# A change to a kernel

A Trainium2 kernel in raw Bass. Each change is traced through the code before it is run; then its result is given, and at the end why.

## The inputs

From the reference program:

~~~python
kernel_name = 'mk_adj_resnorm_d2_adj_r2_90cfc2'
~~~

The reference program's inputs, by name, type and shape:

~~~text
x: float32 [4096, 128]
adj: float32 [4096, 4096]
L0_gnn_x2: float32 [4096, 128]
L0_gnn_eps1: float32 [1]
L0_gnn_eps2: float32 [1]
L0_gnn_W1: float32 [3, 128, 128]
L0_gnn_b1: float32 [3, 128]
L0_gnn_W2: float32 [3, 128, 128]
L0_gnn_b2: float32 [3, 128]
L0_gnn_Wm: float32 [128, 256]
L0_gnn_bm: float32 [128]
L1_gnn_gcn_w: float32 [128, 128]
L1_gnn_gcn_b: float32 [128]
L1_gnn_ln_g: float32 [128]
L1_gnn_ln_b: float32 [128]
L1_gnn_w_in: float32 [128, 512]
L1_gnn_conv_w: float32 [256, 4]
L1_gnn_conv_b: float32 [256]
L1_gnn_w_xp: float32 [256, 40]
L1_gnn_w_dt: float32 [8, 256]
L1_gnn_b_dt: float32 [256]
L1_gnn_A_log: float32 [256, 16]
L1_gnn_D_skip: float32 [256]
L1_gnn_w_out: float32 [256, 128]
~~~

## The kernel

This version passes the check below. Parts that the changes do not touch are left out, as marked.

~~~python
from contextlib import ExitStack
import concourse.bass as bass
from concourse import mybir
F32 = mybir.dt.float32
F32R = mybir.dt.float32r
ALU = mybir.AluOpType
ACT = mybir.ActivationFunctionType
P = 128
N = 4096
D = 128
TILE = 512
TILES = N // TILE
KB = N // P
CH = 4
CHUNKS = KB // CH
CHC = CH * TILE
# ... lines 17 to 19 left out
LAYERS = 3
DI = 256
H = 2
S = 16
R = 8
TAPS = 4
EPS = 1e-5
# ... lines 27 to 43 stand in the diff
              conv_b, w_xp, w_dt, b_dt, A_log, D_skip, w_out, out):
    POOL_B = POOL
    ctx = ExitStack()
    with ctx:
        def sem(name):
            return ctx.enter_context(nc.semaphore(name))
        def sb(name, shape, dt=F32, stack=ctx):
            return stack.enter_context(nc.sbuf_tensor(name, shape, dt))
        adjT = nc.dram_tensor("adjT", ((TILES - 1) * CHUNKS * P, CHC), F32, kind="Internal").ap()
        b_dram = nc.dram_tensor("b_dram", (2 * S, TILE), F32, kind="Internal").ap()
        mid = nc.dram_tensor("mid", (N, D), F32, kind="Internal").ap()
# ... lines 55 to 92 left out
        state = sb("state", [P, S, H])
# ... lines 94 to 101 left out
        at = [sb(f"at{k}", [P, CH, TILE], F32, A) for k in range(2)]
# ... lines 103 to 111 left out
        B = ExitStack()
        NADJ = 4
        adjc = [sb(f"adjc{k}", [P, CH, TILE], F32, B) for k in range(NADJ)]
        sel = sb("sel", [P, 2 * S], F32R, B)
        w_dth = sb("w_dth", [P, DI], F32R, B)
        w_dtl = sb("w_dtl", [P, DI], F32R, B)
        axT = sb("axT", [P, TILE], F32, B)
        gT = sb("gT", [P, TILE], F32, B)
        hn = sb("hn", [P, RG, D], F32, B)
        hT = sb("hT", [P, TAPS - 1 + TILE], F32, B)
        u = [sb(f"u{k}", [P, H, TILE], F32, B) for k in range(2)]
        sz = [sb(f"sz{k}", [P, RG, DI], F32, B) for k in range(2)]
        sp_a = sb("sp_a", [P, H, TILE], F32, B)
        sp_r = sb("sp_r", [P, H, TILE], F32, B)
        dt_ = [sb(f"dt{k}", [P, H, TILE], F32, B) for k in range(2)]
        dtu = [sb(f"dtu{k}", [P, H, TILE], F32, B) for k in range(2)]
        bc = [sb(f"bc{k}", [P, TILE], F32R, B) for k in range(2)]
        NDA, NPR, NHS = 4, 4, 4
        LAG = 4
        dA = [sb(f"dA{k}", [P, H, 1 + TILE], F32, B) for k in range(NDA)]
        dBuV = [sb(f"dBuV{k}", [P, H, 1 + TILE], F32, B) for k in range(2)]
        dBuP = [sb(f"dBuP{k}", [P, H, 1 + TILE], F32, B) for k in range(2)]
        hs = [sb(f"hs{k}", [P, H, 1 + TILE], F32, B) for k in range(NHS)]
        pr = [sb(f"pr{k}", [P, H, TILE], F32, B) for k in range(NPR)]
        skip = sb("skip", [P, H, TILE], F32, B)
        yg = sb("yg", [P, RG, DI], F32, B)
        y = sb("y", [P, H, TILE], F32, B)
        b_sb = [sb(f"b_sb{k}", [P, 2, TILE], F32, B) for k in range(2)]
        b_rows = sb("b_rows", [S, TILE], F32, B)
        o_n = sb("o_n", [P, RG, D], F32, B)
        B.close()
        yT = ctx.enter_context(nc.psum_tensor("yT", [P, 2 * TILE], F32))
        turned0 = at + adjc + at
        bank = [yT[:, 0:TILE], yT[:, TILE:]]
        bank += [ctx.enter_context(nc.psum_tensor(f"bank{i}", [P, TILE], F32)) for i in range(2, 8)]
        acc = [bank[0], bank[1]]
        lay = [bank[2], bank[3]]
        mrg = bank[4][:, :].rearrange("p (g d) -> p g d", g=RG)
        accB, M0, M1 = bank[7], bank[2], bank[3]
        O = bank[4][:, :].rearrange("p (g d) -> p g d", g=RG)
        last_out = (O, bank[5][:, :].rearrange('p (g d) -> p g d', g=RG))
# ... lines 153 to 188 left out
        bcdt_product, bcdt_high, bcdt_low = sem("bcdt_product"), sem("bcdt_high"), sem("bcdt_low")
        dt_product = sem("dt_product")
        sp_abs_relu = sem("sp_abs_relu")
        sp_exp, sp_one_plus, sp_log = sem("sp_exp"), sem("sp_one_plus"), sem("sp_log")
        sp_error, sp_corrected, dt_ready = sem("sp_error"), sem("sp_corrected"), sem("dt_ready")
        dtu_ready = sem("dtu_ready")
# ... lines 195 to 201 stand in the diff
        C_multiplied, summed = sem("C_multiplied"), sem("summed")
        skip_ready, y_turned, y_ready = sem("skip_ready"), sem("y_turned"), sem("y_ready")
        y_gated, projected = sem("y_gated"), sem("projected")
        last_summed = sem("last_summed")
        last_gated, last_projected = sem("last_gated"), sem("last_projected")
        o_mean, o_squares, o_var_eps, o_inv_dev = sem("o_mean"), sem("o_squares"), sem("o_var_eps"), sem("o_inv_dev")
        o_stats, o_mean_var = sem("o_stats"), sem("o_mean_var")
        o_mean_scaled, o_normed = sem("o_mean_scaled"), sem("o_normed")
        out_stored = sem("out_stored")
        last_stored = [sem(f"last_stored{k}") for k in range(2)]
        zeroed, selectors_ready, w_dt_parts = sem("zeroed"), sem("selectors_ready"), sem("w_dt_parts")
        WLOADS = 32
        XB = KB // XP
        def nB(n):
# ... lines 216 to 226 stand in the diff
            return (nB(n) + NPB * par) % 2
        def dBu(n, par):
# ... lines 229 to 241 stand in the diff
            if isinstance(it, int) and it <= 0:
                wait(eng, chunk_low, c + 1 if it == 0 else 0)
            elif c == 0:
                eng.wait_ge(low_by_pool, it)
            else:
                eng.wait_ge(chunk_low, (CHUNKS - 1) * it + c + 1)
# ... lines 248 to 255 left out
        def load_x(eng, src, k, part):
            tiles = slice(XB // CH * part, XB // CH * (part + 1))
            eng.dma_start(xs[k][:, XB * part:XB * (part + 1), :].rearrange("p (t m) d -> p t (m d)", m=CH),
                          src.rearrange("(t p m) d -> p t (m d)", p=P, m=CH)[:, tiles]).then_inc(x_in[2 * part + k], 16)
        @block.sync
        def _(sp):
# ... lines 262 to 267 left out
            def stage_a(it, store):
                for c in range(CHUNKS):
# ... lines 270 to 274 left out
                    load_rows(sp, (0, 1), 0 if isinstance(after, int) and after == TILES else after, (c + NROWS) % CHUNKS)
# ... lines 276 to 289 left out
            def load_adj(a, chunks):
                for c in chunks:
                    if isinstance(a, int) and a == 1 and c < NADJ:
                        sp.wait_ge(chunk_multiplied, CHUNKS * TILES + c + 3)
                    wait(sp, adjT_multiplied, CHUNKS * (a - 1) + c - NADJ + 1)
                    sp.dma_start(adjc[c % NADJ][:, :, :].rearrange("p m t -> p (m t)"),
                                 adjT[bass.ds(((a - 1) * CHUNKS + c) * P, P), :]).then_inc(adjT_in[c % NADJ], 16)
            def load_res(b, par):
                wait(sp, projected, b - 1)
# ... lines 299 to 326 left out
        def _(pool):
# ... lines 328 to 331 left out
            def load(dst, src):
# ... lines 333 to 343 left out
            for k, b in enumerate((b1, b2)):
                for l in range(LAYERS):
                    load(bias_sb[:, k, l:l + 1], b[l].rearrange("(p o) -> p o", o=1))
            load(eps_sb[:, 0:1], eps1.partition_broadcast(P))
            load(eps_sb[:, 1:2], eps2.partition_broadcast(P))
# ... lines 349 to 351 left out
            load(gcn_b_sb[:, :], gcn_b.rearrange("(p o) -> p o", o=1))
            load(ln_g_sb[:, :], ln_g.rearrange("(p o) -> p o", o=1))
            load(ln_b_sb[:, :], ln_b.rearrange("(p o) -> p o", o=1))
            for h in range(H):
                for dst, src in ((conv_b_sb, conv_b), (b_dt_sb, b_dt), (D_sb, D_skip)):
                    load(dst[:, h:h + 1], src.rearrange("(h p o) -> h p o", h=H, o=1)[h])
            pool.wait_ge(chunk_turned, 2)
            load_x(pool, x2, 1, 2)
            load(conv_w_sb[:, :, :], conv_w.rearrange("(h p) k -> p h k", h=H))
            for at_ in (2 * S, 6 * S):
                load(w_dt_sb[at_:at_ + R, :], w_dt)
            load(A_sb[:, :, :], A_log.rearrange("(h p) s -> p h s", h=H))
# ... lines 364 to 373 left out
            load(w_nat[:, 0:LAYERS, :], W1.rearrange("l o d -> o l d"))
            load(w_nat[:, LAYERS:2 * LAYERS, :], W2.rearrange("l o d -> o l d"))
            load(w_nat[:, 2 * LAYERS:, :].rearrange("p k d -> p (k d)"), Wm)
            load(w_in_sb[:, :], w_in)
            load(gcn_w_sb[:, :], gcn_w)
            load(bm_sb[:, :], bm.partition_broadcast(P))
            load(w_out_sb[:, :, :], w_out.rearrange("(h p) d -> p h d", h=H))
            v = w_xp.rearrange("(h p) j -> p h j", h=H)
            for half in range(2):
                load(w_xp_sb[:, :, 4 * S * half:4 * S * half + 2 * S], v[:, :, R:])
                load(w_xp_sb[:, :, 4 * S * half + 2 * S:4 * S * half + 2 * S + R], v[:, :, 0:R])
            assert len(loads) == WLOADS, len(loads)
# ... lines 386 to 389 left out
            def norm(it):
# ... lines 391 to 393 left out
                nc.gpsimd.tensor_tensor(nb[:, :], mr[:, :], rs[:, :], ALU.mult).then_inc(a_mean_scaled, 1)
# ... lines 395 to 398 left out
                pool.dma_start(xm[:, bass.ds(it * CH, CH), :].rearrange("p m d -> p (m d)"),
                               mid[bass.ds(it * TILE, TILE), :].rearrange("(p m) d -> p (m d)", m=CH)).then_inc(x1_in, 16)
# ... lines 401 to 418 left out
            nc.gpsimd.memset(state[:, :, :], 0.0).then_inc(zeroed, 1)
# ... lines 420 to 423 left out
            def front_rs(a):
# ... lines 425 to 427 left out
                nc.gpsimd.tensor_tensor(nb[:, :], mr[:, :], rs[:, :], ALU.mult).then_inc(f_mean_scaled, 1)
            def tail_rs(b):
                pool.wait_ge(o_var_eps, b + 1)
                nc.gpsimd.tensor_tensor(rs2[:, :], ve2[:, :], neg_half[:, :], ALU.pow).then_inc(o_inv_dev, 1)
                pool.wait_ge(o_inv_dev, b + 1)
                nc.gpsimd.tensor_tensor(nb2[:, :], mr2[:, :], rs2[:, :], ALU.mult).then_inc(o_mean_scaled, 1)
# ... lines 434 to 445 stand in the diff
                    if tail and n == AT['pool_tail_rs']:
# ... lines 447 to 459 stand in the diff
            front_rs(0)
            stage_a_over(pool)
            for a in dA:
                nc.gpsimd.memset(a[:, :, 0:1], 0.0).then_inc(zeroed, 1)
            window(0, 0, False, True)
            window(1, 1, True, True)
# ... lines 466 to 472 left out
        def _(act):
# ... lines 474 to 482 left out
            def hi(it, c):
                n = CHUNKS * it + c
                act.wait_ge(chunk_turned, n + 1)
                wait(act, chunk_multiplied, n - 1)
# ... lines 487 to 498 left out
            def norm_apply(it):
                act.wait_ge(a_mean_scaled, it + 1)
                wait(act, x1_stored, 16 * it)
# ... lines 502 to 504 left out
            def stage_a(it, mlp, norm):
                for c in range(CHUNKS):
# ... lines 507 to 513 left out
                    load_rows(act, (2, 3), 0 if isinstance(after, int) and after == TILES else after, (c + NROWS) % CHUNKS)
# ... lines 515 to 527 left out
            for h in range(H):
                for k in range(TAPS):
                    nc.scalar.activation(w_nat[:, TAPS * h + k, :], bank[7][:, P * h:P * h + P], ACT.Copy,
# ... lines 531 to 543 left out
            nc.scalar.activation(A_sb[:, :, :], A_sb[:, :, :], ACT.Exp).then_inc(small_prep, 1)
# ... lines 545 to 554 left out
            def front_ax(a):
                act.wait_ge(ax1_summed, a + 1)
                wait(act, gcn_product, a)
# ... lines 558 to 574 left out
            def front_hn(a):
                act.wait_ge(f_mean_scaled, a + 1)
                wait(act, h_turned, a)
# ... lines 578 to 580 left out
            def front_hT(a):
                act.wait_ge(h_turned, a + 1)
                wait(act, z_product, H * a)
                nc.scalar.activation(hT[:, 0:TAPS - 1], hT[:, TILE:TILE + TAPS - 1], ACT.Copy).then_inc(history_kept, 1)
                act.wait_ge(history_kept, a + 1)
                nc.scalar.activation(hT[:, TAPS - 1:], M1[:, :], ACT.Identity, bias=ln_b_sb[:, :], scale=ln_g_sb[:, :])\
# ... lines 587 to 590 left out
            def front_u(a, par):
                wait(act, y_gated, a - 1)
                for h, m in enumerate((M0, M1)):
                    act.wait_ge(conv_summed, H * a + h + 1)
                    nc.scalar.activation(u[par][:, h, :], m[:, :], ACT.Silu, bias=conv_b_sb[:, h:h + 1]).then_inc(u_ready, 1)
            def front_gate(a, par):
                for h, m in enumerate((M0, M1)):
# ... lines 598 to 601 left out
            def front_bc(a, par, m=M0):
                act.wait_ge(bcdt_product, a + 1)
                wait(act, C_spread, S * (a - 1))
# ... lines 605 to 607 left out
                act.dma_start(b_dram[S * par:S * par + S, :], b_rows[:, :]).then_inc(b_stored, 16)
            def front_sp(a, par, step, ms=(M1, M0)):
                if step == 0:
                    act.wait_ge(dt_product, H * (a + 1))
                    wait(act, dt_ready, a)
# ... lines 613 to 615 left out
                else:
                    act.wait_ge(sp_abs_relu, 4 * a + 4)
                    nc.scalar.activation(sp_a[:, :, :], sp_a[:, :, :], ACT.Exp, scale=-1.0).then_inc(sp_exp, 1)
                    act.wait_ge(sp_exp, a + 1)
                    nc.scalar.activation(dtu[par][:, :, :], sp_a[:, :, :], ACT.Identity, bias=1.0).then_inc(sp_one_plus, 1)
                    act.wait_ge(sp_one_plus, a + 1)
                    nc.scalar.activation(dt_[par][:, :, :], dtu[par][:, :, :], ACT.Ln).then_inc(sp_log, 1)
            def skip_term(b, par):
                wait(act, summed, S * (b - 1) + 1)
                for h in range(H):
                    nc.scalar.activation(skip[:, h, :], u[par][:, h, :], ACT.Copy, scale=D_sb[:, h:h + 1])\
                        .then_inc(skip_ready, 1)
            def tail_copy(b):
                for h in range(H):
                    act.wait_ge(y_turned, H * b + h + 1)
# ... lines 631 to 653 stand in the diff
                    if k < 0:
                        act.wait_ge(scanned, S * LAST + k + 1)
                        nc.scalar.activation(state[:, k % S, :], hs[k % NHS][:, :, TILE], ACT.Copy)\
                            .then_inc(state_kept, 1)
                    if n == 0:
                        act.wait_ge(dt_ready, LAST + 1)
                    elif n == 1:
                        act.wait_ge(C_multiplied, S * LAST)
                    else:
                        act.wait_ge(scanned, S * LAST + n - 1)
# ... lines 664 to 671 stand in the diff
                        tail_copy(LAST - 1)
                    if n == AT['act_ts']:
                        tail_stats(LAST - 1)
                    if n == AT['act_tail']:
                        tail_norm(LAST - 1)
            def window(b, par, tail, front):
                for n in range(S):
                    k = n - LAG
                    if k >= 0 or tail:
                        act.wait_ge(scanned, S * b + k + 1)
                        nc.scalar.activation(state[:, k % S, :], hs[k % NHS][:, :, TILE], ACT.Copy)\
                            .then_inc(state_kept, 1)
                    if n < S:
# ... lines 685 to 703 stand in the diff
                        if n == AT['act_g']:
                            front_relu(b + 1)
                        if n == AT['act_fs']:
                            front_stats(b + 1)
                        if n == AT['act_hn']:
                            front_hn(b + 1)
                        if n == AT['act_hT']:
                            front_hT(b + 1)
                        if n == AT['act_silu']:
                            front_silu(b + 1, 1 - par)
                        if n == AT['act_bc']:
                            front_bc(b + 1, 1 - par)
                        if n == AT['act_sp']:
                            front_sp(b + 1, 1 - par, 0)
                        if n == AT['act_exp']:
# ... lines 719 to 726 stand in the diff
                        tail_copy(b - 1)
                    if tail and n == AT['act_ts']:
                        tail_stats(b - 1)
                    if tail and n == AT['act_tail']:
                        tail_norm(b - 1)
            def tail_stats(b):
                act.wait_ge(projected, b + 1)
                wait(act, o_mean_scaled, b)
                wait(act, out_stored, 16 * b)
                for q in range(RG):
                    nc.scalar.activation(o_n[:, q, :], O[:, q, :], ACT.Identity, scale=-1.0 / D, accum_out=mr2[:, q:q + 1])\
                        .then_inc(o_mean, 1)
                act.wait_ge(o_mean, RG * (b + 1))
                for q in range(RG):
                    nc.scalar.activation(o_n[:, q, :], O[:, q, :], ACT.Square, bias=mr2[:, q:q + 1],
# ... lines 742 to 744 left out
            def tail_norm(b):
                act.wait_ge(o_mean_scaled, b + 1)
                wait(act, out_stored, 16 * b)
# ... lines 748 to 753 left out
            front_hT(0)
            act.preload_act_table_set("silu_and_others")
            stage_a_over(act)
            front_u(0, 0)
            front_bc(0, 0, bank[6])
            front_gate(0, 0)
# ... lines 760 to 765 stand in the diff
                window(2 * i + 2, 0, True, True)
                window(2 * i + 3, 1, True, True)
            window(6, 0, True, True)
            window_last()
            for j in range(2):
                act.wait_ge(y_turned, H * (TILES - 1) + j + 1)
                if j == 0:
                    act.wait_ge(projected, TILES - 1)
                nc.scalar.activation(y[:, :, TILE // 2 * j:TILE // 2 * (j + 1)], bank[j][:, :].rearrange("p (h t) -> p h t", h=H),
# ... lines 775 to 781 left out
        def _(dve):
# ... lines 783 to 788 left out
            def transpose(it, c):
                n = CHUNKS * it + c
                dve.wait_ge(rows_in[c % NROWS], 16 * Q * (CHUNKS // NROWS * it + c // NROWS + 1))
                if isinstance(it, int) and it == TILES and c >= 2:
                    dve.wait_ge(chunk_multiplied, CHUNKS * TILES + (c - 5 if c > 5 else 0))
                else:
                    wait_low(dve, it, c - 2)
                    if not (isinstance(it, int) and it == 0):
                        dve.wait_ge(chunk_stored[c % 2], 16 * (CHUNKS // 2 * (it - 1) + c // 2 + 1))
                half = GROUPS // 2
                for j in range(2):
                    src = rows[c % NROWS][:, half * j:half * j + half, :]
                    into = turned0[c] if isinstance(it, int) and it == TILES else at[c % 2]
# ... lines 802 to 805 left out
            def lo(it, c):
                n = CHUNKS * it + c
                dve.wait_ge(chunk_high, n + 1)
                wait(dve, chunk_multiplied, n - 1)
                nc.vector.tensor_tensor(al[c % 2][:, :], at[c % 2][:, :, :].rearrange("p m t -> p (m t)"),
                                        ah[c % 2][:, :], ALU.subtract).then_inc(chunk_low, 1)
            def norm_stats(it):
                last_one = isinstance(it, int) and it == TILES - 1
                dve.wait_ge(stacks_merged, it + 1)
                wait(dve, x1_normed, RG * it)
                nc.vector.tensor_tensor(ysum[:, :, :], mrg, bm_sb[:, :].unsqueeze(1).to_broadcast([P, RG, D]), ALU.add)\
# ... lines 817 to 822 left out
                nc.vector.tensor_tensor(ysum[:, :, :], ysum[:, :, :], res[1 if last_one else 0][:, :, :], ALU.add).then_inc(x_added, 1)
# ... lines 824 to 833 left out
                nc.vector.tensor_scalar(mr[:, :], mv[:, :, 0], -1.0, 0.0, ALU.mult, ALU.add)
                nc.vector.tensor_scalar(ve[:, :], mv[:, :, 1], EPS, 0.0, ALU.add, ALU.add).then_inc(a_var_eps, 1)
            def stage_a(it, mlp, norm):
                for c in range(CHUNKS):
# ... lines 838 to 844 left out
                    elif c == 0 and mlp:
# ... lines 846 to 848 left out
                    if isinstance(it, int) and it == 1 and c == 0:
# ... lines 850 to 852 left out
            def weights_kept():
                for k in range(2):
                    dve.wait_ge(weights_turned, 4 * (k + 1))
                    nc.vector.tensor_copy(w_T[:, 4 * k:4 * k + 4, :].rearrange("p a b -> p (a b)"), bank[5 + k][:, :])\
# ... lines 857 to 866 left out
            for h in range(H):
                dve.wait_ge(w_taps_turned, TAPS * (h + 1))
                nc.vector.tensor_copy(w_cv_sb[:, h, :, :].rearrange("p a b -> p (a b)"), bank[5 + h][:, :]).then_inc(w_taps_ready, 1)
# ... lines 870 to 876 left out
            def front_g(a):
# ... lines 878 to 887 left out
                nc.vector.tensor_scalar(mr[:, :], mv[:, :, 0], -1.0, 0.0, ALU.mult, ALU.add)
                nc.vector.tensor_scalar(ve[:, :], mv[:, :, 1], EPS, 0.0, ALU.add, ALU.add).then_inc(f_var_eps, 1)
# ... lines 890 to 893 left out
            def front_spd(a, par):
                dve.wait_ge(sp_one_plus, a + 1)
                nc.vector.scalar_tensor_tensor(sp_a[:, :, :], dtu[par][:, :, :], -1.0, sp_a[:, :, :], ALU.add, ALU.subtract)\
                    .then_inc(sp_error, 1)
            def front_dt(a, par, step):
# ... lines 899 to 901 left out
                elif step == 1:
                    dve.wait_ge(sp_corrected, a + 1)
                    dve.wait_ge(sp_log, a + 1)
                    nc.vector.tensor_tensor(dt_[par][:, :, :], dt_[par][:, :, :], sp_r[:, :, :], ALU.add).then_inc(dt_ready, 1)
                else:
                    dve.wait_ge(dt_ready, a + 1)
                    nc.vector.tensor_tensor(dtu[par][:, :, :], dt_[par][:, :, :], u[par][:, :, :], ALU.mult).then_inc(dtu_ready, 1)
            def tail_gate(b, par):
                dve.wait_ge(summed, S * (b + 1))
                dve.wait_ge(gate_ready, 2 * b + 2)
                nc.vector.tensor_tensor(yg[:, :, :].rearrange("p q d -> p (q d)"), yT[:, :],
                                        sz[par][:, :, :].rearrange("p q d -> p (q d)"), ALU.mult).then_inc(y_gated, 1)
            def last_gate():
                dve.wait_ge(gate_ready, 2 * TILES)
                for j in range(2):
                    dve.wait_ge(last_summed, j + 1)
                    nc.vector.tensor_tensor(yg[:, 2 * j:2 * j + 2, :].rearrange("p q d -> p (q d)"), yT[:, TILE * j:TILE * j + TILE],
                                            sz[1][:, 2 * j:2 * j + 2, :].rearrange("p q d -> p (q d)"), ALU.mult)\
                        .then_inc(last_gated, 1)
            def tail_stats(b):
# ... lines 922 to 931 left out
                nc.vector.tensor_scalar(mr2[:, :], mv2[:, :, 0], -1.0, 0.0, ALU.mult, ALU.add)
                nc.vector.tensor_scalar(ve2[:, :], mv2[:, :, 1], EPS, 0.0, ALU.add, ALU.add).then_inc(o_var_eps, 1)
            def window(b, par, tail, front):
                for n in range(S + 2):
                    if n < S and n not in POOL_B:
                        dve.wait_ge(B_spread, NVB * b + n - nB(n) + 1)
                        if n == 0:
                            dve.wait_ge(dtu_ready, b + 1)
                        wait(dve, scanned, S * b + n - 1)
                        nc.vector.tensor_tensor(dBuV[dve_slot(n, par)][:, :, 1:], dtu[par][:, :, :],
                                                spread_bank("B", n)[:, :].unsqueeze(1).to_broadcast([P, H, TILE]), ALU.mult)\
                            .then_inc(dBu_by_dve, 1)
                    k = n - 1
                    if 0 <= k < S:
                        dve.wait_ge(dA_ready, H * (S * b + k + 1))
                        if k in POOL_B:
                            dve.wait_ge(dBu_by_pool, NPB * b + nB(k) + 1)
                        else:
# ... lines 950 to 956 stand in the diff
                    k = n - 2
                    if k >= 0:
                        dve.wait_ge(C_spread, S * b + k + 1)
                        dve.wait_ge(scanned, S * b + k + 1)
                        wait(dve, summed, S * b + k - NPR + 1)
                        nc.vector.tensor_tensor(pr[k % NPR][:, :, :], hs[k % NHS][:, :, 1:],
                                                spread_bank("C", k)[:, :].unsqueeze(1).to_broadcast([P, H, TILE]), ALU.mult)\
                            .then_inc(C_multiplied, 1)
                    if tail and n == AT['dve_gate']:
                        tail_gate(b - 1, 1 - par)
                    if front:
                        if n == AT['dve_bc']:
                            front_bclo(b + 1, 1 - par)
                        if n == AT['dve_sp']:
                            front_spd(b + 1, 1 - par)
                        if 0 <= n - AT['dve_dt'] < 3:
                            front_dt(b + 1, 1 - par, n - AT['dve_dt'])
            def window_last():
                for n in range(S + 2):
# ... lines 976 to 982 stand in the diff
                    if 0 <= k < S:
                        if k == 0:
                            dve.wait_ge(dBu_by_dve, NVB * LAST + 1)
                        else:
                            dve.wait_ge(dBu_by_pool, NPB * LAST + k)
                        dve.wait_ge(state_kept, S * (LAST - 1) + max(k + 1, min(S, S + k - NHS + 1)))
# ... lines 989 to 995 stand in the diff
                    if k >= 0:
                        dve.wait_ge(C_spread, S * LAST + k + 1)
                        dve.wait_ge(scanned, S * LAST + k + 1)
                        dve.wait_ge(summed, S * LAST + k - NPR + 1)
                        nc.vector.tensor_tensor(pr[k % NPR][:, :, :], hs[k % NHS][:, :, 1:],
                                                last_spread(k)[:, :].unsqueeze(1).to_broadcast([P, H, TILE]), ALU.mult)\
                            .then_inc(C_multiplied, 1)
                    if n == AT['dve_gate']:
                        tail_gate(LAST - 1, 0)
# ... lines 1005 to 1008 left out
            front_bclo(0, 0, bank[6])
# ... lines 1010 to 1012 left out
            dve.wait_ge(zeroed, 2 + NDA)
# ... lines 1014 to 1023 left out
        def _(pe):
            mm = nc.tensor.matmul
            def chunk(it, c):
                n = CHUNKS * it + c
                wait_low(pe, it, c)
                for k in range(2):
                    if c == 0:
                        wait(pe, layer_in[k], it)
                    if isinstance(it, int) and it == 0 and CH * c % XB == 0:
                        part = CH * c // XB
# ... lines 1034 to 1037 left out
                    for m in range(CH):
                        b = CH * c + m
# ... lines 1040 to 1048 left out
                    elif k == 1:
# ... lines 1050 to 1065 left out
            def weights():
                pe.wait_ge(weights_in, 16 * WLOADS)
                pe.wait_ge(consts_set, 4)
                for j in range(2 * LAYERS + 2):
                    nc.tensor.transpose(bank[5 + j // 4][:, D * (j % 4):D * (j % 4) + D], w_nat[:, j, :], ident[:, :])\
                        .then_inc(weights_turned, 1)
                for h in range(H):
                    nc.tensor.transpose(bank[7][:, P * h:P * h + P], w_in_sb[:, P * h:P * h + P], ident[:, :]).then_inc(w_in_turned, 1)
# ... lines 1074 to 1087 left out
            for h in range(H):
                for k in range(TAPS):
                    nc.tensor.transpose(bank[5 + h][:, P * k:P * k + P], w_nat[:, TAPS * h + k, :], ident[:, :])\
                        .then_inc(w_taps_turned, 1)
            def adj_tile0(blocks):
                for b in blocks:
                    c, m = b // CH, b % CH
# ... lines 1095 to 1100 left out
                    elif m == CH - 1:
# ... lines 1102 to 1108 left out
            def adj_blocks(a, b0, b1):
                for b in range(b0, b1):
                    c, m = b // CH, b % CH
                    if m == 0:
                        pe.wait_ge(adjT_in[c % NADJ], 16 * (CHUNKS // NADJ * (a - 1) + c // NADJ + 1))
                    if b == 0:
                        wait(pe, ax1_ready, a)
                    last = mm(accB[:, :], xm[:, b, :], adjc[c % NADJ][:, m, :], start=(b == 0), stop=(b == KB - 1))
# ... lines 1117 to 1120 left out
                    elif m == CH - 1:
                        last.then_inc(adjT_multiplied, 1)
            def front_gcn(a):
                pe.wait_ge(ax1_ready, a + 1)
                wait(pe, sp_abs_relu, 4 * a)
                mm(M0[:, :], gcn_w_sb[:, :], axT[:, :], start=True, stop=True).then_inc(gcn_product, 1)
            def front_gtr(a):
                pe.wait_ge(gcn_relu, a + 1)
                for q in range(RG):
                    last = nc.tensor.transpose(M0g[:, q, :], gT[:, P * q:P * q + P], ident[:, :])
# ... lines 1131 to 1136 stand in the diff
            def front_xc(a, j0, j1):
                for j in range(j0, j1):
                    h, k = j // TAPS, j % TAPS
                    if j == 0:
                        pe.wait_ge(h_ready, a + 1)
                    last = mm((M0, M1)[h][:, :], w_cv_sb[:, h, k, :], hT[:, k:k + TILE], start=(k == 0), stop=(k == TAPS - 1))
                    if k == TAPS - 1:
                        last.then_inc(conv_summed, 1)
            def front_z(a, h):
                m = (M0, M1)[h]
# ... lines 1147 to 1152 left out
            def front_dbc(a, par, m=M0):
                if not (isinstance(a, int) and a == 0):
# ... lines 1155 to 1157 left out
                    last = mm(m[:, :], w_xp_sb[:, h, :], u[par][:, h, :], start=(h == 0), stop=(h == 1))
                last.then_inc(bcdt_product, 1)
            def front_dtp(a, par, ms=(M1, M0)):
                pe.wait_ge(bcdt_low, a + 1)
                pe.wait_ge(b_rows_ready, a + 1)
                for h, m in enumerate(ms):
# ... lines 1164 to 1171 stand in the diff
                    wait(pe, C_multiplied, S * bb + m + 1)
            def spread_B(b, n, par):
                if n == 0:
                    pe.wait_ge(bcdt_low, b + 1)
                bank_free(b, "B", n)
                mm(spread_bank("B", n)[:, :], sel[:, n:n + 1].to_broadcast([P, P]), bc[par][:, :], start=True, stop=True).then_inc(B_spread, 1)
            def spread_C(b, n, par):
                if n not in C_IN_O:
                    bank_free(b, "C", n)
                elif n == C_IN_O[0]:
                    wait(pe, o_normed, RG * (b - 1))
                else:
                    pe.wait_ge(C_multiplied, S * b + C_IN_O[C_IN_O.index(n) - 1] + 1)
                mm(spread_bank("C", n)[:, :], sel[:, S + n:S + n + 1].to_broadcast([P, P]), bc[par][:, :], start=True, stop=True).then_inc(C_spread, 1)
            def last_spread_C(n):
                if n == S - 1:
                    pe.wait_ge(scanned, S * LAST + S - 1)
                elif n == C_IN_O[0]:
                    pe.wait_ge(o_normed, RG * (LAST - 1))
                elif n in C_IN_O:
                    pe.wait_ge(C_multiplied, S * LAST + C_IN_O[C_IN_O.index(n) - 1] + 1)
                elif n == in_bank5[0]:
                    pe.wait_ge(dBu_by_dve, NVB * LAST + 1)
                    pe.wait_ge(C_multiplied, S * LAST)
                else:
                    pe.wait_ge(C_multiplied, S * LAST + in_bank5[in_bank5.index(n) - 1] + 1)
                mm(last_spread(n)[:, :], sel[:, S + n:S + n + 1].to_broadcast([P, P]), bc[1][:, :], start=True, stop=True).then_inc(C_spread, 1)
# ... lines 1199 to 1203 left out
            def sum_skip(b):
                pe.wait_ge(skip_ready, H * (b + 1))
                wait(pe, y_ready, H * b)
                for h in range(H):
                    add_turned(skip, h, first=True)
            def sum_state(b, n):
                pe.wait_ge(C_multiplied, S * b + n + 1)
# ... lines 1211 to 1213 left out
            def tail_turn(b):
                pe.wait_ge(y_gated, b + 1)
                for h in range(H):
                    for q in range(RG):
                        last = nc.tensor.transpose(bank[h][:, P * q:P * q + P], yg[:, q, P * h:P * h + P], ident[:, :])
                    last.then_inc(y_turned, 1)
            def tail_out(b, par, groups, then):
                if groups[0] == 0:
                    pe.wait_ge(y_ready, H * (b + 1))
                    wait(pe, o_normed, RG * b)
                    if then:
                        pe.wait_ge(C_multiplied, S * (b + 1) + C_IN_O[-1] + 1)
# ... lines 1226 to 1231 left out
                    last.then_inc(projected, 1)
            def adj_step(b, n, front, adj_):
                m = AT['pe_gcn']
                if n < m and front:
                    adj_blocks(b + 1, AHEAD + sum(PLAN[:n]), AHEAD + sum(PLAN[:n + 1]))
                if n >= m and adj_:
# ... lines 1238 to 1244 stand in the diff
                            sum_state(b - 1, k)
                    if front and n == AT['pe_gcn']:
                        front_gcn(b + 1)
                    if front and n == AT['pe_gtr']:
                        front_gtr(b + 1)
                    if n == AT['pe_tr']:
                        adj_step(b, n, front, adj_)
                        if front:
# ... lines 1253 to 1257 left out
                    if tail and 0 <= n - AT['pe_out'] < 2:
                        half = RG // 2 * (n - AT['pe_out'])
                        tail_out(b - 1, 1 - par, range(half, half + RG // 2), True)
                    if n < S and n != AT['pe_tr']:
                        adj_step(b, n, front, adj_)
                    if front:
                        front_xc(b + 1, sum(CONV[:n]), sum(CONV[:n + 1]))
                        if n == AT['pe_z']:
                            front_z(b + 1, 0)
                            front_z(b + 1, 1)
                        if n == AT['pe_dbc']:
                            front_dbc(b + 1, 1 - par)
                        if n == AT['pe_dt']:
                            front_dtp(b + 1, 1 - par)
                    if tail and n == AT['pe_turn']:
                        tail_turn(b - 1)
                    if n > 0 and front:
                        spread_C(b, n - 1, par)
                    elif n > 0:
                        last_spread_C(n - 1)
                    if front and n == S:
# ... lines 1279 to 1292 left out
            front_dbc(0, 0, bank[6])
# ... lines 1294 to 1296 left out
            front_dtp(0, 0, (bank[4], bank[6]))
# ... lines 1298 to 1309 left out
            for k in LATE:
                pe.wait_ge(C_multiplied, S * (TILES - 1) + k + 1)
# ... lines 1312 to 1321 left out
            pe.wait_ge(C_multiplied, S * TILES)
# ... lines 1323 to 1325 left out
            for j in range(2):
                pe.wait_ge(last_gated, j + 1)
                for h in range(H):
                    for k in range(2):
                        last = nc.tensor.transpose(bank[j][:, P * (2 * h + k):P * (2 * h + k) + P],
# ... lines 1331 to 1342 left out
def kernel(**inputs):
# ... lines 1344 to 1349 left out
    for name in _INS:
        a = np.ascontiguousarray(inputs[name])
        arrays[f"in_{name}"] = a
        args.append(nc.dram_tensor(f"in_{name}", a.shape, _mybir.dt.from_np(a.dtype), kind="ExternalInput").ap())
    out = nc.dram_tensor("out", (4096, 128), _mybir.dt.float32, kind="ExternalOutput").ap()
# ... lines 1355 to 1357 left out
~~~

## The check

Each version is built for the chip and then run in the instruction-level simulator with its race detector on. The run must end, and the outputs must be finite and agree with the reference within bounds. A version can fail by a data race, a semaphore race, a deadlock, NaN or inf, wrong values, a read of memory that it has not written, or a refusal by the build. The simulator fills memory that was never written with NaN and refuses most reads of bytes that still belong to an earlier tile.

## Change 1, to the kernel above

~~~diff
--- before.py
+++ after.py
@@ -27,17 +27,21 @@
 def wait(eng, sem, value):
     if not isinstance(value, int) or value > 0:
         eng.wait_ge(sem, value)
-AT = dict(pool_rs=5, pool_tail_rs=13, dve_dt=14, act_hn=7, act_hT=8, act_silu=11, act_bc=13,
+AT = dict(pool_rs=5, pool_tail_rs=13, dve_dt=14, act_hn=5, act_hT=6, act_silu=11, act_bc=13,
           act_sp=14, act_exp=14, act_ts=13, act_tail=15, dve_bc=11, dve_sp=14, dve_gate=1, pe_gcn=2, pe_gtr=3, pe_tr=6,
-          pe_z=9, pe_dbc=10, pe_dt=11, pe_turn=2, pe_out=9, act_b0=15, act_b1=2, act_b2=5, act_b3=9, act_ax=4, act_g=4, act_fs=6,
-          act_start=1, act_skip=2, act_y=4)
+          pe_z=9, pe_dbc=10, pe_dt=11, pe_turn=2, pe_out=9, act_b0=15, act_ax=2, act_g=2, act_fs=4,
+          act_start=1, act_skip=2, act_y=3)
 FILL = (1, 1, 6, 1, 0, 0, 0, 9, 8)
 CONV = (0, 0, 0, 0, 0, 0, 0, 4, 4, 0, 0, 0, 0, 0, 0, 0)
 PLAN = (2, 4, 1, 2, 3, 3, 3, 0, 0, 0, 0, 2, 3, 3, 3, 3)
 AHEAD = sum(PLAN[AT['pe_gcn']:])
 C_IN_O = (0, 2, 4, 6)
-POOL = (1, 3, 5, 7, 9, 11, 13, 15)
-POOL_AFTER = 3
+POOL = (1, 2, 3, 4, 5, 6, 7, 9, 11, 13, 15)
+IN_BANK = (1, 2, 3, 4, 5, 6)
+CARRIED = tuple(k for k in range(S) if k not in IN_BANK)
+B_LOADS = ((1, 2), (3, 4), (5, 6), (7, 9), (11, 13), (15,))
+B_LOAD_AT = {3: 2, 5: 3, 8: 4, 11: 5}
+POOL_AFTER = {n: 2 if n <= 7 else 3 for n in POOL}
 SUM_AFTER = 3
 LATE = (S - 2, S - 1)
 def gnn_mamba(nc, x, adj, x2, eps1, eps2, W1, b1, W2, b2, Wm, bm, gcn_w, gcn_b, ln_g, ln_b, w_in, conv_w,
@@ -195,7 +199,8 @@
         B_spread, C_spread = sem("B_spread"), sem("C_spread")
         b_rows_ready, b_stored = sem("b_rows_ready"), sem("b_stored")
         b_in = [sem(f"b_in{k}") for k in range(2)]
-        b_even_in = [sem(f"b_even_in{k}") for k in range(2)]
+        last_b_in = [sem(f"last_b_in{k}") for k in range(3)]
+        half_scanned = sem("half_scanned")
         dA_ready, start_set = sem("dA_ready"), sem("start_set")
         dBu_by_dve, dBu_by_pool = sem("dBu_by_dve"), sem("dBu_by_pool")
         scanned, state_kept = sem("scanned"), sem("state_kept")
@@ -216,11 +221,12 @@
             return sum(1 for k in POOL_B if k < n)
         NPB = len(POOL_B)
         NVB = S - NPB
-        ring = [it for n in range(S + 2) for it in (("B", n), ("C", n - 2))
-                if (it[0] == "B" and n < S and n not in POOL_B) or (it[0] == "C" and n >= 2 and n - 2 not in C_IN_O)]
-        assert len(ring) % 2 == 0
+        turns = {5: [("B", 0), ("C", 1), ("C", 3), ("C", 5), ("C", 7), ("C", 8), ("B", 12), ("C", 11), ("C", 12), ("C", 14)],
+                 6: [("B", 8), ("B", 10), ("C", 9), ("C", 10), ("B", 14), ("C", 13), ("C", 15)]}
+        bank_of = {it: k for k in turns for it in turns[k]}
+        dA_bank = {1: M1, 2: bank[6], 3: M1, 4: bank[6], 5: bank[6], 6: bank[6]}
         def spread_bank(kind, n):
-            return bank[4] if kind == "C" and n in C_IN_O else bank[5 + ring.index((kind, n)) % 2]
+            return bank[4] if kind == "C" and n in C_IN_O else bank[bank_of[kind, n]]
         def dve_slot(n, par):
             return (n - nB(n) + NVB * par) % 2
         def pool_slot(n, par):
@@ -229,13 +235,14 @@
             return dBuP[pool_slot(n, par)] if n in POOL_B else dBuV[dve_slot(n, par)]
         LAST = TILES - 1
         last_dA = ((M0, M1), (bank[7], bank[6]))
-        b_even = adjc[0:2]
         in_bank5 = [k for k in range(S - 1) if k not in C_IN_O]
         def last_spread(n):
             return bank[4] if n in C_IN_O else M0 if n == S - 1 else bank[5]
         def last_B(n):
-            i = n // 2
-            return b_sb[i // 2 % 2][:, i % 2:i % 2 + 1, :] if n % 2 else b_even[i // 4][:, i % 4:i % 4 + 1, :]
+            i = n - 1 if n < 5 else n - 5
+            return (b_sb[i // 2] if n < 5 else adjc[i // CH])[:, i % (2 if n < 5 else CH):i % (2 if n < 5 else CH) + 1, :]
+        def last_dBu(n):
+            return (dBuV[1], dBuP[1], dBuV[0], dBuP[0])[n % 4]
         def wait_low(eng, it, c):
             if c < 0:
                 it, c = it - 1, c + CHUNKS
@@ -434,12 +441,12 @@
             def window(b, par, tail, front):
                 for n in range(S):
                     if n in POOL_B:
-                        pair = nB(n) // 2
-                        pool.wait_ge(b_in[pair % 2], 16 * (NPB // 4 * b + pair // 2 + 1))
-                        wait(pool, scanned, S * b + (n - POOL_AFTER if n >= POOL_AFTER else -1) + 1)
+                        load = nB(n) // 2
+                        pool.wait_ge(b_in[load % 2], 16 * (len(B_LOADS) // 2 * b + load // 2 + 1))
+                        wait(pool, scanned, S * b + n - POOL_AFTER[n] + 1 if n > 1 else S * b)
                         pool.wait_ge(dtu_ready, b + 1)
                         nc.gpsimd.tensor_tensor(dBu(n, par)[:, :, 1:], dtu[par][:, :, :],
-                                                b_sb[pair % 2][:, nB(n) % 2:nB(n) % 2 + 1, :].to_broadcast([P, H, TILE]),
+                                                b_sb[load % 2][:, nB(n) % 2:nB(n) % 2 + 1, :].to_broadcast([P, H, TILE]),
                                                 ALU.mult).then_inc(dBu_by_pool, 1)
                     if front and n == AT['pool_rs']:
                         front_rs(b + 1)
@@ -447,13 +454,13 @@
                         tail_rs(b - 1)
             def window_last():
                 for n in range(1, S):
-                    if n % 2:
-                        pool.wait_ge(b_in[n // 4 % 2], 16 * (NPB // 4 * LAST + n // 8 + 1))
+                    if n < 5:
+                        pool.wait_ge(b_in[(n - 1) // 2], 16 * (len(B_LOADS) // 2 * LAST + 1))
                     else:
-                        pool.wait_ge(b_even_in[n // 8], 16)
+                        pool.wait_ge(last_b_in[(n - 5) // CH], 16)
                     pool.wait_ge(dtu_ready, LAST + 1)
                     pool.wait_ge(scanned, S * LAST + n - 3)
-                    nc.gpsimd.tensor_tensor(dBu(n, 1)[:, :, 1:], dtu[1][:, :, :], last_B(n).to_broadcast([P, H, TILE]),
+                    nc.gpsimd.tensor_tensor(last_dBu(n)[:, :, 1:], dtu[1][:, :, :], last_B(n).to_broadcast([P, H, TILE]),
                                             ALU.mult).then_inc(dBu_by_pool, 1)
                     if n == AT['pool_tail_rs']:
                         tail_rs(LAST - 1)
@@ -631,23 +638,24 @@
                     if h == 0:
                         wait(act, projected, b)
                     nc.scalar.activation(y[:, h, :], bank[h], ACT.Copy).then_inc(y_ready, 1)
-            def load_B(b, par, pair):
-                if pair == 0:
+            def load_B(b, par, load):
+                if load == 0:
                     act.wait_ge(b_stored, 16 * (b + 1))
-                wait(act, dBu_by_pool, NPB * b + 2 * pair - 2)
-                rows_ = b_dram[S * par:S * par + S, :].rearrange("(k two) t -> two k t", two=2)[1]
-                act.dma_start(b_sb[pair % 2][:, :, :], rows_[2 * pair:2 * pair + 2, :].partition_broadcast(P))\
-                    .then_inc(b_in[pair % 2], 16)
-            def load_B_even():
+                wait(act, dBu_by_pool, NPB * b + (2 * load - 2 if load > 1 else 2 * load - 3))
+                states = B_LOADS[load]
+                k = states[0]
+                rows_ = b_dram[S * par:S * par + S, :]
+                if states[-1] - k == 2:
+                    rows_ = rows_.rearrange("(k two) t -> two k t", two=2)[1][k // 2:k // 2 + 2, :]
+                else:
+                    rows_ = rows_[k:k + len(states), :]
+                act.dma_start(b_sb[load % 2][:, 0:len(states), :], rows_.partition_broadcast(P)).then_inc(b_in[load % 2], 16)
+            def load_B_rest():
                 act.wait_ge(adjT_multiplied, CHUNKS * LAST)
-                rows_ = b_dram[S:2 * S, :].rearrange("(k two) t -> two k t", two=2)[0]
-                for j in range(2):
-                    act.dma_start(b_even[j][:, :, :], rows_[4 * j:4 * j + 4, :].partition_broadcast(P)).then_inc(b_even_in[j], 16)
-            def load_B_last(pair):
-                act.wait_ge(dBu_by_pool, NPB * LAST + (4 * pair - 5 if pair > 1 else 0))
-                rows_ = b_dram[S:2 * S, :].rearrange("(k two) t -> two k t", two=2)[1]
-                act.dma_start(b_sb[pair % 2][:, :, :], rows_[2 * pair:2 * pair + 2, :].partition_broadcast(P))\
-                    .then_inc(b_in[pair % 2], 16)
+                for j in range(3):
+                    many = min(CH, S - 5 - CH * j)
+                    act.dma_start(adjc[j][:, 0:many, :], b_dram[S + 5 + CH * j:S + 5 + CH * j + many, :].partition_broadcast(P))\
+                        .then_inc(last_b_in[j], 16)
             def window_last():
                 for n in range(S):
                     k = n - LAG
@@ -664,8 +672,6 @@
                     for h in range(H):
                         nc.scalar.activation(last_dA[n % 2][h][:, :], dt_[1][:, h, :], ACT.Exp, scale=A_sb[:, h, n:n + 1])\
                             .then_inc(dA_ready, 1)
-                    if n in (AT['act_b1'], AT['act_b2'], AT['act_b3']):
-                        load_B_last(1 + (AT['act_b1'], AT['act_b2'], AT['act_b3']).index(n))
                     if n == AT['act_skip']:
                         skip_term(LAST, 1)
                     if n == 3:
@@ -685,19 +691,25 @@
                         if n == 0:
                             act.wait_ge(dt_ready, b + 1)
                         wait(act, scanned, S * b + n - NDA + 1)
+                        if n == 2:
+                            wait(act, C_multiplied, S * b)
+                        elif n == 3:
+                            act.wait_ge(half_scanned, len(IN_BANK) * b + 1)
+                        elif 4 <= n <= 6:
+                            act.wait_ge(half_scanned, len(IN_BANK) * b + (2 if n == 4 else n - 1))
                         for h in range(H):
-                            nc.scalar.activation(dA[n % NDA][:, h, 1:], dt_[par][:, h, :], ACT.Exp,
+                            nc.scalar.activation(dA_bank[n][:, :] if n in IN_BANK and h == 0 else dA[n % NDA][:, h, 1:], dt_[par][:, h, :], ACT.Exp,
                                                  scale=A_sb[:, h, n:n + 1]).then_inc(dA_ready, 1)
                     first = n - AT['act_start']
                     for k in range(first, S if n == S - 1 else min(first + 1, S - 1)):
-                        if not 0 <= k < S:
+                        if k not in CARRIED:
                             continue
                         same = [j for j in range(-S, k) if (j % S in POOL_B) == (k in POOL_B)]
                         wait(act, scanned, S * b + same[-2] + 1)
                         wait(act, state_kept, S * (b - 1) + k + 1)
                         nc.scalar.activation(dBu(k, par)[:, :, 0], state[:, k, :], ACT.Copy).then_inc(start_set, 1)
-                    if n in (AT['act_b1'], AT['act_b2'], AT['act_b3']):
-                        load_B(b, par, 1 + (AT['act_b1'], AT['act_b2'], AT['act_b3']).index(n))
+                    if n in B_LOAD_AT:
+                        load_B(b, par, B_LOAD_AT[n])
                     if front:
                         if n == AT['act_ax']:
                             front_ax(b + 1)
@@ -719,8 +731,9 @@
                             front_sp(b + 1, 1 - par, 1)
                         if n == AT['act_b0']:
                             load_B(b + 1, 1 - par, 0)
+                            load_B(b + 1, 1 - par, 1)
                             if isinstance(b, int) and b == LAST - 1:
-                                load_B_even()
+                                load_B_rest()
                     if n == AT['act_skip']:
                         skip_term(b, par)
                     if tail and n == AT['act_y']:
@@ -760,6 +773,7 @@
             front_sp(0, 0, 0, (bank[4], bank[6]))
             front_sp(0, 0, 1)
             load_B(0, 0, 0)
+            load_B(0, 0, 1)
             window(0, 0, False, True)
             window(1, 1, True, True)
             with act.Fori(0, 2) as i:
@@ -950,7 +964,15 @@
                             dve.wait_ge(dBu_by_dve, NVB * b + k - nB(k) + 1)
                         wait(dve, state_kept, S * b + k - NHS + 1)
                         wait(dve, C_multiplied, S * b + k - NHS + 1)
-                        dve.wait_ge(start_set, S * b + k + 1)
+                        if k in IN_BANK:
+                            wait(dve, state_kept, S * (b - 1) + k + 1)
+                            last = nc.vector.tensor_tensor_scan(hs[k % NHS][:, 0, 1:], dA_bank[k][:, :], dBu(k, par)[:, 0, 1:],
+                                                                state[:, k, 0:1], ALU.mult, ALU.add)
+                            last.then_inc(half_scanned, 1)
+                            nc.vector.tensor_tensor_scan(hs[k % NHS][:, 1, 1:], dA[k % NDA][:, 1, 1:], dBu(k, par)[:, 1, 1:],
+                                                         state[:, k, 1:2], ALU.mult, ALU.add).then_inc(scanned, 1)
+                    if k in CARRIED:
+                        dve.wait_ge(start_set, len(CARRIED) * b + CARRIED.index(k) + 1)
                         flat = [a[:, :, :].rearrange("p h t -> p (h t)") for a in (hs[k % NHS], dA[k % NDA], dBu(k, par))]
                         nc.vector.tensor_tensor_scan(flat[0], flat[1], flat[2], zero[:, :], ALU.mult, ALU.add)\
                             .then_inc(scanned, 1)
@@ -976,7 +998,7 @@
                     if n == 0:
                         dve.wait_ge(B_spread, NVB * LAST + 1)
                         dve.wait_ge(dtu_ready, LAST + 1)
-                        nc.vector.tensor_tensor(dBu(0, 1)[:, :, 1:], dtu[1][:, :, :],
+                        nc.vector.tensor_tensor(last_dBu(0)[:, :, 1:], dtu[1][:, :, :],
                                                 spread_bank("B", 0)[:, :].unsqueeze(1).to_broadcast([P, H, TILE]), ALU.mult)\
                             .then_inc(dBu_by_dve, 1)
                     k = n - 1
@@ -989,7 +1011,7 @@
                         dve.wait_ge(C_multiplied, S * LAST + k - NHS + 1)
                         for h in range(H):
                             dve.wait_ge(dA_ready, H * (S * LAST + k) + h + 1)
-                            last = nc.vector.tensor_tensor_scan(hs[k % NHS][:, h, 1:], last_dA[k % 2][h][:, :], dBu(k, 1)[:, h, 1:],
+                            last = nc.vector.tensor_tensor_scan(hs[k % NHS][:, h, 1:], last_dA[k % 2][h][:, :], last_dBu(k)[:, h, 1:],
                                                                 state[:, k, h:h + 1], ALU.mult, ALU.add)
                         last.then_inc(scanned, 1)
                     k = n - 2
@@ -1131,6 +1153,7 @@
                 last.then_inc(g_turned, 1)
             def front_tr(a):
                 pe.wait_ge(f_normed, RG * (a + 1))
+                wait(pe, half_scanned, len(IN_BANK) * (a - 1) + 3)
                 for q in range(RG):
                     last = nc.tensor.transpose(M1[:, P * q:P * q + P], hn[:, q, :], ident[:, :])
                 last.then_inc(h_turned, 1)
@@ -1164,8 +1187,11 @@
                     mm(m[:, :], w_dth[:, P * h:P * h + P], bc[par][:, :], start=True, stop=False)
                     mm(m[:, :], w_dtl[:, P * h:P * h + P], bc[par][:, :], start=False, stop=True).then_inc(dt_product, 1)
             def bank_free(b, kind, n):
-                i = ring.index((kind, n))
-                (k, m), bb = (ring[i - 2], b) if i >= 2 else (ring[i - 2], b - 1)
+                turn = turns[bank_of[kind, n]]
+                i = turn.index((kind, n))
+                if (kind, n) == ("B", 8):
+                    pe.wait_ge(half_scanned, len(IN_BANK) * (b + 1))
+                (k, m), bb = turn[i - 1], b if i >= 1 else b - 1
                 if k == "B":
                     wait(pe, dBu_by_dve, NVB * bb + m - nB(m) + 1)
                 else:
@@ -1238,7 +1264,7 @@
                     adj_blocks(b + 2, sum(PLAN[m:n]), sum(PLAN[m:n + 1]))
             def window(b, par, tail, front, adj_):
                 for n in range(S + 1):
-                    if front and n % 2 and n + 1 < S:
+                    if front and n + 1 < S and n + 1 not in POOL_B:
                         spread_B(b, n + 1, par)
                     if tail and n == 0:
                         for k in LATE:
~~~

### Trace

1. Hunks in order.
- `AT` moves several Act steps. `POOL` grows to 11 states, and `IN_BANK`, `CARRIED`, `B_LOADS`, `B_LOAD_AT` and a per-state `POOL_AFTER` appear.
- `last_b_in` (3) replaces `b_even_in`, and `half_scanned` is new.
- `turns`/`bank_of` replace `ring` for banks 5 and 6. `dA_bank` puts half of dA in M1 (bank 3) or bank 6.
- `last_B` and `last_dBu` pick new buffers for the last window.
- Pool `window`/`window_last` take new load indices and waits.
- `load_B` has new waits and row shapes, and `load_B_rest` fills `adjc[0..2]`.
- Act `window`: waits before bank writes, `CARRIED` starts, and `load_B` for loads 0 and 1 at n=15.
- DVE: two scans per IN_BANK state with an initial value from `state`.
- PE: `front_tr` waits on `half_scanned`, `bank_free` uses `turns`, and the `spread_B` condition changes.

2. Counts. NPB=11 and NVB=5 (0, 8, 10, 12, 14). CARRIED is 0, 7, 8..15, so 10 states. Both NPB and NVB are odd, so `dve_slot` and `pool_slot`, with their `par` term, keep alternating across windows. Act starts run k=0..13 at n=1..14 and k=14, 15 at n=15. Ten `start_set` increments per window match `len(CARRIED) * b + CARRIED.index(k) + 1`.

3. Is each bank 5/6 spread covered? `turns` holds B 0, 8, 10, 12, 14 and the twelve C outside `C_IN_O`, once each. Samples: C11 follows B12 and waits dBu_by_dve 5b+4, the fourth DVE product. B0 of the next window follows C14 with bb=b-1. Each predecessor's last reader is named by `bank_free`.

4. dA in M1. n=1 writes after `dt_ready` b+1, by which time the earlier M1 product has been consumed. n=3 waits half_scanned 6b+1 (k=1). `front_tr` for a=b+1 waits 6b+3 (k=3). M1 is closed by those three lines.

5. dA in bank 6. n=2 waits C_multiplied 16b, which is C15 of b-1, the last of turn 6. n=4 waits 6b+2, n=5 waits 6b+4, n=6 waits 6b+5: the previous users 2, 4, 5. B8 waits `len(IN_BANK) * (b + 1)`, which is k=6. In window 0, bank 6 is drained before `dt_ready` 1.

6. Could this deadlock? PE n=7 needs scan 6. Scan 6 needs Act n=6, scan 5 and Pool 6. Act issues the n=6 exps before `front_hT`, whose transpose stands at PE n=6, ahead of B8. PE n=11's B12 needs C8 multiplied, at DVE n=10. PE n=13's B14 needs C10 multiplied, at DVE n=12, and C10 was spread at PE n=11. No cycle appears.

7. The IN_BANK scans take a `[P,1]` SBUF initial value. DVE waits state_kept 16(b-1)+k+1 before the read, and Act rewrites it only after `scanned`. The ScalarE and VectorE queues are strict FIFO in the Trainium skill's PSUM page, so the second scan's `scanned` stands behind the first. The last window already scans by halves from `state` this way.

8. Pool dBu slots. n=3 waits k=1; n=9 waits k=6, its slot's last user; n=2 waits 16b+1, past state 15 of the window before. In the last window, `last_dBu(n)` repeats every 4 and Pool waits for k=n-4. n=1 takes dBuP[1], last used by state 13 of window 6, and waits 16*7-2, exactly k=13. These fit.

9. `b_sb` loads. Pool takes `load = nB(n) // 2`: states (1,2) (3,4) (5,6) (7,9) (11,13) (15). Loads 0, 2, 4 fill `b_sb[0]` and loads 1, 3, 5 fill `b_sb[1]`. Cumulative Pool products at the end of each load are 2, 4, 6, 8, 10, 11. For load 2 the wait is 11b+2, load 3 11b+4, load 4 11b+6, load 5 11b+8. Each equals the end of the load two earlier.

10. Loads 0 and 1 across the window boundary. The line is `wait(act, dBu_by_pool, NPB * b + (2 * load - 2 if load > 1 else 2 * load - 3))`.
- Load 0 overwrites `b_sb[0]`, last holding load 4 of the previous window, which is finished at 11(b-1)+10 = 11b-1. The wait asks 11b-3, finished through state 9 only.
- Load 1 overwrites `b_sb[1]`, last holding load 5 (state 15), finished at 11b. The wait asks 11b-1, finished through state 13 only.
For b=1, load 0 waits 8 where 10 is needed, and load 1 waits 10 where 11 is needed.

11. Does another wait close it? At window 0, n=15 Act has waited scanned 12 (`k = n - LAG` = 11, the exp wait, and the start of k=15 with `same[-2]` = 11). That proves Pool product 11, the ninth. Pool 13 needs only scan 10 done, and nothing shows it finished. `b_stored` tracks Act's own DMA. `front_sp` at n=14 waits PE's `dt_product` from PE n=11 and Act's own counters, among the printed lines. `tail_norm` comes after the load. So `act.dma_start(b_sb[load % 2]...)` for load 0 writes both rows of `b_sb[0]` while Pool's product for 13 may read row 1.

12. Load 1 is no better. Pool 15 waits scan 12 and load 5's DMA, and Act has not seen scan 12. Its read of `b_sb[1]` row 0 is unordered with the new write. That is a data race too, on the second load.

13. Remaining places. `load_B_rest` waits all 56 `adjT_multiplied`; counts 4, 4, 3 match `last_B` and `(n - 5) // CH`. `last_spread` in bank 5 waits B0 and all of C. Nothing further is found.

14. Weighing: load 0 at the end of window 0 comes first, a missing order between an Act-issued DMA write and a Pool read of `b_sb[0]`. It follows from the counts on every schedule, even if Pool is usually early. The data race on `b_sb[1]` stands one DMA later. The forecast is a data race.

Verdict before the run: it fails with a data race (chance of passing: 6 in 100).

### Result

The version failed with a data race.

~~~text
RaceCondition: Single-core race (core 0)
WRITE(b_sb0) without proper synchronization with prior op READ(b_sb0) which is Pool instruction #119, but this WRITE is only synchronized with Pool instructions through #118. The current op is SDMA packets on HWDGE queue of Activation (qActDynamicHW) engines 0,1,2,3,4,5,6,7,8,9,10,11,12,13,14,15 (#145 on engine 0).
Prior Instruction I-837 :  PL TensorTensor wait:S[dtu_ready]>=1 out=[dt.float32@dBuP1_set+1:[[1026, 128], [513, 2], [1, 512]]] in=[dt.float32@dtu0_set:[[1024, 128], [1, 1024]], dt.float32@b_sb0_set+512:[[1024, 128], [0, 2], [1, 512]]] op=AluOpType.mult  update:S[dBu_by_pool]++1
Current Instruction I-1902 : ACT DMACopy wait:S[dBu_by_pool]>=8 out=[dt.float32@b_sb0_set:[[1024, 128], [1, 1024]]] in=[dt.float32@b_dram_set+8704:[[0, 128], [1, 1024]]] queue=qActDynamicHW mode=Copy oob_is_err=True cce_op=AluOpType.bypass single_packet=False ant_dge_precooked=True  update:S[b_in0]+=16
~~~

## Trying a fix

Step 10 found it, with step 11. I-1902 is load 0 for b=1, waiting S[dBu_by_pool]>=8. I-837, Pool #119, is state 13's product, the tenth, reading row 1 (+512) of `b_sb0`. The repair must ask 11b-1 for load 0 and 11b for load 1.

~~~diff
--- before.py
+++ after.py
@@ -642,5 +642,5 @@
                 if load == 0:
                     act.wait_ge(b_stored, 16 * (b + 1))
-                wait(act, dBu_by_pool, NPB * b + (2 * load - 2 if load > 1 else 2 * load - 3))
+                wait(act, dBu_by_pool, NPB * b + (2 * load - 2 if load > 0 else -1))
                 states = B_LOADS[load]
                 k = states[0]
~~~

For b=1 the waits become 10 and 11, the ends of loads 4 and 5, so both rewrites and the increments of `b_in` follow Pool's last use. The new risk is a deadlock, with Act at n=15 waiting for Pool 15. That product needs load 5 from Act n=11 and scan 12, whose start is set at Act n=13, so no cycle appears. A second fault in left-out lines, or one hidden by this early stop, remains possible. Chance of passing: 84 in 100.

The patched version passed the check.

The run confirms that with 11b-1 for load 0 and 11b for load 1 the whole check passes; nothing was run on a chip. The patch cures the fault by order, and each count is exactly the slot's last product. It gives up an overlap: Act at n=15 now waits for Pool's state 15 before load 1, `load_B_rest` and `tail_norm`. The one line also mends load 1, which no run tested alone.

## Why change 1 failed

A reload of a two-slot ring must be ordered after the consumer's last read of the load two earlier, also across the window boundary. Here the wait for the consumer's cumulative count at the end of that load has to give this order, since no other wait does. Before the change, four equal pairs made `2 * pair - 2` right there: 8b-2 is the end of pair 2.

A chip could be harmed too: the Trainium skill's overview says engines synchronise only through semaphores, and none here holds the DMA write behind Pool's read.

The trace in hindsight. The forecast was right, for the reported cause. Step 10 decided it and step 11 named the pair.

One detail of step 11 is false: among the printed lines, `front_sp` also has `wait(act, dt_ready, a)`, and `dt_ready` is raised by DVE, not by Act. Act had already waited for that same count at n=0, so it orders nothing new and the conclusion stands.

Step 11's view of `front_sp` partly rests on left-out lines; the message settles that nothing there ordered Pool's read. Steps 4 and 5 also lean on unprinted prologue and front lines.

Step 12's second fault, load 1 over Pool's state 15 read of `b_sb[1]`, follows from the code but was not reached. The patched version lacks it: load 1 waits 11b, so Pool's state 15 is done, and that product had waited for load 5 to land.

To carry over. When a change makes the groups loaded into a two-slot ring uneven, list the consumer's cumulative count at the end of each group and compare it with each reload's wait, above all for the first loads of the next window.
